# Whole kernel, hand-scheduled over five engine queues: gated cross-attention, top-6 routing with capacity lists, streamed expert and shared FFN with split-precision matmuls

A Trainium2 kernel in raw Bass, reviewed for correctness before it was run.

## The reference

~~~python
import numpy as np
import jax
import jax.numpy as jnp
def _softmax(x, axis=-1):
    return jax.nn.softmax(x, axis=axis)
def _gelu(x):
    return jax.nn.gelu(x, approximate=True)
def _silu(x):
    return jax.nn.silu(x)
def _sigmoid(x):
    return jax.nn.sigmoid(x)
def _layernorm(x, axis=-1, eps=1e-05):
    m = jnp.mean(x, axis=axis, keepdims=True)
    v = jnp.var(x, axis=axis, keepdims=True)
    return (x - m) / jnp.sqrt(v + eps)
def _scatter_add(tgt, idx, src, axis=0):
    return tgt.at[idx].add(src)
def _segment_sum(src, seg, n):
    return jax.ops.segment_sum(src, seg, n)
kernel_name = 'mk_flamingo_gated_d1_seqx_r4_f1c723'
def setup_inputs(seed: int=0):
    np.random.seed(seed)
    _w = jnp.asarray
    def _rec_inputs():
        import jax
        import jax.numpy as jnp
        _rk = jax.random.key(seed)
        x = 7.22e-05 + 1 * jax.random.normal(jax.random.fold_in(_rk, 1), (4, 512, 512), jnp.float32)
        _lenS = 512 - jax.random.randint(jax.random.fold_in(_rk, 7), (4,), 0, max(1, 512 // 4) + 1, jnp.int32)
        _lenS2 = 512 - jax.random.randint(jax.random.fold_in(_rk, 8), (4,), 0, max(1, 512 // 4) + 1, jnp.int32)
        _ctx_1024P = jax.random.normal(jax.random.fold_in(_rk, 11), (4, 16, 256), jnp.float32)
        _ctx_1024c = jax.random.dirichlet(jax.random.fold_in(_rk, 511), 0.3 * jnp.ones((16,), jnp.float32), (4, 512))
        _ctx_1024t = jnp.einsum('bsk,bkd->bsd', _ctx_1024c, _ctx_1024P)
        _ctx_1024t = _ctx_1024t * jax.lax.rsqrt(jnp.mean(jnp.square(_ctx_1024t)) + 1e-12) * 0.953939
        ctx_1024 = 2.81802e-05 + 1.00001 * (_ctx_1024t + 0.3 * jax.random.normal(jax.random.fold_in(_rk, 611), (4, 512, 256), jnp.float32))
        _g = jax.random.normal(jax.random.fold_in(_rk, 9001), (2, 1), jnp.float32)
        _g = jnp.sign(_g) * jnp.maximum(jnp.abs(_g), 1.0) + (_g == 0) * 1.0
        g_xattn = _g[0]
        g_ffn = _g[1]
        return (x, ctx_1024, g_xattn, g_ffn)
    x, ctx_1024, g_xattn, g_ffn = _rec_inputs()
    def _L0_xattn_setup():
        import jax, jax.numpy as jnp
        import numpy as np
        key = jax.random.key(seed)
        ks = jax.random.split(key, 6)
        B, L, N, C, D = (8, 128, 512, 256, 128)
        return {'teacher_logits': jax.random.normal(ks[0], (B, L, N), dtype=jnp.float32), 'teacher_features': jax.random.normal(ks[1], (B, N, C), dtype=jnp.float32), 'Wq': jax.random.normal(ks[2], (D, C), dtype=jnp.float32) * (1.0 / np.sqrt(C)), 'bq': jnp.zeros((D,), dtype=jnp.float32), 'Wk': jax.random.normal(ks[3], (D, C), dtype=jnp.float32) * (1.0 / np.sqrt(C)), 'bk': jnp.zeros((D,), dtype=jnp.float32)}
    _L0_xattn_all = _L0_xattn_setup()
    _L0_xattn_in = {k: v for k, v in _L0_xattn_all.items() if k in ('Wq', 'bq', 'Wk', 'bk')}
    del _L0_xattn_all
    def _L0_ffn_setup():
        import jax, jax.numpy as jnp
        import numpy as np
        H = 512
        F = 352
        E = 64
        TOP_K = 6
        CAP = 128
        SCALE = 1.0
        F_SH = 2 * F
        B, S = (1, 512)
        key = jax.random.key(seed)
        ks = jax.random.split(key, 8)
        s = 0.02
        return {'hidden_states': jax.random.normal(ks[0], (B, S, H), jnp.float32), 'gate_w': jax.random.normal(ks[1], (E, H), jnp.float32) * s, 'w_gate': jax.random.normal(ks[2], (E, H, F), jnp.float32) * s, 'w_up': jax.random.normal(ks[3], (E, H, F), jnp.float32) * s, 'w_down': jax.random.normal(ks[4], (E, F, H), jnp.float32) * s, 'sh_gate': jax.random.normal(ks[5], (F_SH, H), jnp.float32) * s, 'sh_up': jax.random.normal(ks[6], (F_SH, H), jnp.float32) * s, 'sh_down': jax.random.normal(ks[7], (H, F_SH), jnp.float32) * s}
    _L0_ffn_all = _L0_ffn_setup()
    _L0_ffn_in = {k: v for k, v in _L0_ffn_all.items() if k in ('gate_w', 'w_gate', 'w_up', 'w_down', 'sh_gate', 'sh_up', 'sh_down')}
    del _L0_ffn_all
    return {'x': x, 'ctx_1024': ctx_1024, 'g_xattn': g_xattn, 'g_ffn': g_ffn, 'L0_xattn_Wq': _L0_xattn_in['Wq'], 'L0_xattn_bq': _L0_xattn_in['bq'], 'L0_xattn_Wk': _L0_xattn_in['Wk'], 'L0_xattn_bk': _L0_xattn_in['bk'], 'L0_ffn_gate_w': _L0_ffn_in['gate_w'], 'L0_ffn_w_gate': _L0_ffn_in['w_gate'], 'L0_ffn_w_up': _L0_ffn_in['w_up'], 'L0_ffn_w_down': _L0_ffn_in['w_down'], 'L0_ffn_sh_gate': _L0_ffn_in['sh_gate'], 'L0_ffn_sh_up': _L0_ffn_in['sh_up'], 'L0_ffn_sh_down': _L0_ffn_in['sh_down']}
def reference(x, ctx_1024, g_xattn, g_ffn, L0_xattn_Wq, L0_xattn_bq, L0_xattn_Wk, L0_xattn_bk, L0_ffn_gate_w, L0_ffn_w_gate, L0_ffn_w_up, L0_ffn_w_down, L0_ffn_sh_gate, L0_ffn_sh_up, L0_ffn_sh_down):
    import jax
    import jax.numpy as jnp
    def _L0_xattn_ref(teacher_logits, teacher_features, Wq, bq, Wk, bk):
        import jax, jax.numpy as jnp
        import numpy as np
        query = jnp.einsum('bnc,dc->bnd', teacher_features, Wq) + bq
        key = jnp.einsum('bnc,dc->bnd', teacher_features, Wk) + bk
        energy = jnp.einsum('bnd,bmd->bnm', query, key)
        attention = jax.nn.softmax(energy, axis=-1)
        x_m = jnp.einsum('bln,bmn->blm', teacher_logits, attention)
        return x_m
    def _L0_ffn_ref(hidden_states, gate_w, w_gate, w_up, w_down, sh_gate, sh_up, sh_down):
        import jax, jax.numpy as jnp
        import numpy as np
        H = 512
        F = 352
        E = 64
        TOP_K = 6
        CAP = 128
        SCALE = 1.0
        F_SH = 2 * F
        B, S = (1, 512)
        b, s, _ = hidden_states.shape
        x = hidden_states.reshape(-1, H)
        T = x.shape[0]
        logits = x.astype(jnp.float32) @ gate_w.astype(jnp.float32).T
        scores = jax.nn.softmax(logits, axis=-1)
        topk_w, topk_idx = jax.lax.top_k(scores, TOP_K)
        topk_w = topk_w * SCALE
        eid = topk_idx.reshape(-1)
        x_exp = jnp.repeat(x, TOP_K, axis=0)
        order = jnp.argsort(eid)
        eid_s = eid[order]
        counts = jnp.bincount(eid, length=E)
        starts = jnp.cumsum(counts) - counts
        pos = jnp.arange(T * TOP_K) - starts[eid_s]
        valid = pos < CAP
        pos_c = jnp.where(valid, pos, CAP)
        buf = jnp.zeros((E, CAP + 1, H), x.dtype).at[eid_s, pos_c].set(x_exp[order])
        g = jax.nn.silu(jnp.einsum('ech,ehf->ecf', buf, w_gate))
        u = jnp.einsum('ech,ehf->ecf', buf, w_up)
        d = jnp.einsum('ecf,efh->ech', g * u, w_down)
        out_s = jnp.where(valid[:, None], d[eid_s, pos_c], 0.0)
        out_exp = jnp.zeros_like(out_s).at[order].set(out_s)
        y = jnp.einsum('tkh,tk->th', out_exp.reshape(T, TOP_K, H), topk_w)
        y = y.astype(x.dtype).reshape(b, s, H)
        gs = jax.nn.silu(hidden_states @ sh_gate.T)
        us = hidden_states @ sh_up.T
        y = y + gs * us @ sh_down.T
        return y
    x = x + jnp.tanh(g_xattn[0]) * _L0_xattn_ref(_layernorm(x, axis=-1), ctx_1024, L0_xattn_Wq, L0_xattn_bq, L0_xattn_Wk, L0_xattn_bk)
    x = x + jnp.tanh(g_ffn[0]) * _L0_ffn_ref(_layernorm(x, axis=-1), L0_ffn_gate_w, L0_ffn_w_gate, L0_ffn_w_up, L0_ffn_w_down, L0_ffn_sh_gate, L0_ffn_sh_up, L0_ffn_sh_down)
    return x
_drawn_inputs = setup_inputs
def setup_inputs(seed=0):
    import zlib
    import numpy as np
    out = dict(_drawn_inputs(seed))
    spreads = {'L0_xattn_bq': (0.0, 0.1), 'L0_xattn_bk': (0.0, 2.0)}
    factors = {'L0_ffn_gate_w': 8.0,
     'L0_ffn_w_gate': 8.0,
     'L0_ffn_w_up': 8.0,
     'L0_ffn_w_down': 8.0,
     'L0_ffn_sh_gate': 8.0,
     'L0_ffn_sh_up': 8.0,
     'L0_ffn_sh_down': 8.0}
    for name, (base, spread) in spreads.items():
        noise = np.random.default_rng([zlib.crc32(name.encode()), seed]).standard_normal(out[name].shape)
        drawn = base * np.exp(spread * noise) if base else spread * noise
        out[name] = jnp.asarray(drawn.astype(out[name].dtype))
    for name, factor in factors.items():
        out[name] = (out[name] * factor).astype(out[name].dtype)
    return out
~~~

## The kernel

A first version; none has passed the check yet.

The kernel computes the gated attention block and the gated MoE block in one program. Each engine's instructions are recorded in a queue, and every semaphore token comes from a running count. Operands of the large matmuls are split into a float32r high part and a float32r remainder, and three products are summed to stay close to fp32. Token lists per expert come from repeated top-8 rounds over keys. Expert rows are gathered from a DRAM scratch, and results are added into `y` by accumulating DMAs while the next weights stream in.

~~~python
import concourse.bass as bass
from concourse import mybir
from contextlib import ExitStack
P = 128
B, L, H, C, D = 4, 512, 512, 256, 128
T = B * L
E, F, TOPK, CAP = 64, 352, 6, 128
NT = T // P
NTB = L // P
FSH = 2 * F
ROW = H + E
GU = 4 * F
WALL = 2 * GU + 3 * H
ROWS = T + P
EPS = 1e-5
FP = mybir.dt.float32
FR = mybir.dt.float32r
I32 = mybir.dt.int32
ALU = mybir.AluOpType
ACT = mybir.ActivationFunctionType
AX = mybir.AxisListType
FOUND = -2.0e38
ABSENT = 3.0e38
FKS = [128, 128, F - 256]
def plan_jobs():
    jobs = []
    lead = 7
    tiles = list(range(NT))
    for t in tiles[:lead]:
        jobs += [("s", t, 0), ("s", t, 1)]
    rest = tiles[lead:]
    for e in range(E):
        jobs.append(("e", e))
        if rest and e % 7 == 3:
            t = rest.pop(0)
            jobs += [("s", t, 0), ("s", t, 1)]
    assert not rest
    return jobs, 2 * lead
class Queue:
    def __init__(self, book):
        self.book, self.steps, self.seen = book, [], {}
    def wait(self, *toks):
        for tok in toks:
            if tok is None:
                continue
            name, val = tok
            if self.seen.get(name, 0) < val:
                self.seen[name] = val
                sem = self.book.sem(name)
                self.steps.append(lambda eng, s=sem, v=val: eng.wait_ge(s, v))
    def do(self, fn, tag=None, by=1):
        if tag is None:
            self.steps.append(fn)
            return None
        tok = self.book.tick(tag, by)
        sem = self.book.sem(tag)
        self.steps.append(lambda eng: fn(eng).then_inc(sem, by))
        return tok
    def replay(self, eng):
        for s in self.steps:
            s(eng)
class Book:
    def __init__(self, nc, ctx):
        self.nc, self.ctx, self.sems, self.count = nc, ctx, {}, {}
    def sem(self, name):
        if name not in self.sems:
            self.sems[name] = self.ctx.enter_context(self.nc.semaphore(name))
        return self.sems[name]
    def tick(self, name, by):
        self.count[name] = self.count.get(name, 0) + by
        return (name, self.count[name])
def build(nc, x, ctxt, gx, gf, wq, bq, wk, bk, gw, wg, wu, wd, sg, su, sd, cst, y, rows):
    ctx = ExitStack()
    book = Book(nc, ctx)
    sp, act, pe, dve, pool = (Queue(book) for _ in range(5))
    def sb(stack, name, shape, dt=FP):
        return stack.enter_context(nc.sbuf_tensor(name, shape, dt))
    cs = sb(ctx, "cs", [P, 128 + 16 + 1])
    ident, ktab, pcol = cs[:, 0:128], cs[:, 128:144], cs[:, 144:145]
    SWH = [sb(ctx, f"SWH{s}", [P, WALL], FR) for s in range(2)]
    SWL = [sb(ctx, f"SWL{s}", [P, WALL], FR) for s in range(2)]
    RW = [sb(ctx, f"RW{s}", [P, WALL]) for s in range(2)]
    idx = sb(ctx, "idx", [P, E], I32)
    tg2 = sb(ctx, "tg2", [P, 4])
    tgx, tgf = tg2[:, 2:3], tg2[:, 3:4]
    tiny = sb(ctx, "tiny", [P, 64])
    PS = [ctx.enter_context(nc.psum_tensor(f"PS{i}", [P, 512], FP)) for i in range(8)]
    actx = ExitStack()
    xs = [sb(actx, f"xs{i}", [P, NTB, H]) for i in range(2)]
    cx = sb(actx, "cx", [P, 2, L])
    wqs = sb(actx, "wqs", [P, 2, D])
    wks = sb(actx, "wks", [P, 2, D])
    bqk = sb(actx, "bqk", [P, 2])
    gws = sb(actx, "gws", [P, 4, E])
    lnx = sb(actx, "lnx", [P, NTB, H])
    lTh = sb(actx, "lTh", [P, 4, L], FR)
    lTl = sb(actx, "lTl", [P, 4, L], FR)
    QT = sb(actx, "QT", [P, L])
    KT = sb(actx, "KT", [P, L])
    At = sb(actx, "At", [P, NTB, L])
    ATh = sb(actx, "ATh", [P, 4, L], FR)
    ATl = sb(actx, "ATl", [P, 4, L], FR)
    l2T = sb(actx, "l2T", [P, 4, P])
    r2 = sb(actx, "r2", [P, NTB, ROW])
    st = sb(actx, "st", [P, 2, NTB, 6])
    mv = sb(actx, "mv", [P, 2, NTB, 2])
    rs = sb(actx, "rs", [P, 2, 4, NTB])
    sm = sb(actx, "sm", [P, 8, NTB])
    v8 = sb(actx, "v8", [P, 2, 8])
    mr = sb(actx, "mr", [P, E])
    KM = sb(actx, "KM", [P, 8, 2 * E])
    keyT = sb(actx, "keyT", [P, 1024])
    LA = sb(actx, "LA", [P, P])
    L2 = sb(actx, "L2", [E, 2 * P])
    LF = sb(actx, "LF", [E, P])
    t12 = sb(actx, "t12", [P, 2, E])
    actx.close()
    WH, WL = [None, None], [None, None]
    WH[0], WL[0] = sb(ctx, "WH0", [P, WALL], FR), sb(ctx, "WL0", [P, WALL], FR)
    NXG = 3
    XG = [sb(ctx, f"XG{i}", [P, ROW]) for i in range(NXG)]
    xTh = [sb(ctx, f"xTh{i}", [P, 512], FR) for i in range(2)]
    xTl = [sb(ctx, f"xTl{i}", [P, 512], FR) for i in range(2)]
    sg_ = [sb(ctx, f"sgl{i}", [P, F]) for i in range(1)]
    hg = [sb(ctx, f"hg{i}", [P, F]) for i in range(1)]
    hTh = [sb(ctx, f"hTh{i}", [P, 384], FR) for i in range(1)]
    hTl = [sb(ctx, f"hTl{i}", [P, 384], FR) for i in range(1)]
    ob = [sb(ctx, f"ob{i}", [P, H]) for i in range(2)]
    WH[1], WL[1] = sb(ctx, "WH1", [P, WALL], FR), sb(ctx, "WL1", [P, WALL], FR)
    f32 = lambda ap: ap.bitcast(FP)
    dma = lambda q, out, in_, tag, **kw: q.do(lambda g: g.dma_start(out, in_, **kw), tag, 16)
    def load_x(b):
        sp.wait(x_free.get(b - 2), stored.get(b - 2))
        x_in[b] = dma(sp, xs[b % 2][:, :, :], x[b].rearrange("(i p) n -> p i n", p=P), f"in_x{b % 2}")
    def load_ctx(b):
        sp.wait(ctx_free.get(b - 1))
        c_in[b] = dma(sp, cx[:, :, :], ctxt[b].rearrange("(k p) n -> p k n", p=P), "in_ctx")
    x_in, c_in, x_free, ctx_free, stored = {}, {}, {}, {}, {}
    load_x(0)
    load_ctx(0)
    for o, i in ((wqs, wq), (wks, wk)):
        w_in = dma(sp, o[:, :, :], i.rearrange("(k p) d -> p k d", p=P), "in_w")
    w_in = dma(sp, bqk[:, 0:1], bq, "in_w")
    w_in = dma(sp, bqk[:, 1:2], bk, "in_w")
    cst_in = dma(act, cs[:, :], cst, "in_cst")
    g_in = dma(act, tg2[:, 0:1], gx.to_broadcast([P, 1]), "in_g")
    g_in = dma(act, tg2[:, 1:2], gf.to_broadcast([P, 1]), "in_g")
    gw_in = dma(act, gws[:, :, :], gw.rearrange("(p k) e -> p k e", k=4), "in_gw")
    load_x(1)
    raw_in, raw_free = {}, {}
    def unit(u):
        return slice({"G": 0, "U": GU, "D": 2 * GU}[u], {"G": GU, "U": 2 * GU, "D": WALL}[u])
    def load_raw(n, u):
        t = RW[n % 2]
        sp.wait(*raw_free.get((n - 2, u), ()))
        if n < 2:
            cols = slice(n * F, (n + 1) * F)
            g_, u_, d_ = sg[:, cols], su[:, cols], sd[n * F:(n + 1) * F, :]
        else:
            g_, u_, d_ = wg[n - 2], wu[n - 2], wd[n - 2]
        tag = f"raw{u}{n % 2}"
        if u in "GU":
            src = (g_ if u == "G" else u_).rearrange("(p k) f -> p k f", k=4)
            tok = dma(sp, t[:, unit(u)].rearrange("p (k f) -> p k f", k=4), src, tag)
        else:
            o = 2 * GU
            dma(sp, t[:, o:o + 2 * H].rearrange("p (k n) -> p k n", k=2),
                d_[0:256, :].rearrange("(k p) n -> p k n", p=P), tag)
            tok = dma(sp, t[0:FKS[2], o + 2 * H:o + 3 * H], d_[256:F, :], tag)
        raw_in[n, u] = tok
    for n in range(2):
        for u in "GUD":
            load_raw(n, u)
    set_ready, set_freed = {}, {}
    def pieces(u):
        if u in "GU":
            s = unit(u)
            return [(P, s.start, s.stop)]
        o = 2 * GU
        return [(P, o, o + 2 * H), (FKS[2], o + 2 * H, o + 3 * H)]
    def dest(n):
        return (SWH[n], SWL[n]) if n < 2 else (WH[n % 2], WL[n % 2])
    def split_high(q, n, u, what):
        h, _ = dest(n)
        q.wait(raw_in[n, u], *set_freed.get((n - 2, u), ()))
        for np_, a, b in pieces(u):
            if q is act:
                fn = lambda g, np_=np_, a=a, b=b: g.activation(h[0:np_, a:b], RW[n % 2][0:np_, a:b], ACT.Copy)
            else:
                fn = lambda g, np_=np_, a=a, b=b: g.tensor_copy(h[0:np_, a:b], RW[n % 2][0:np_, a:b])
            tok = q.do(fn, what)
        return tok
    def split_low(q, n, u, high, what):
        h, l = dest(n)
        q.wait(raw_in[n, u], *set_freed.get((n - 2, u), ()), high)
        for np_, a, b in pieces(u):
            tok = q.do(lambda g, np_=np_, a=a, b=b: g.tensor_tensor(
                l[0:np_, a:b], RW[n % 2][0:np_, a:b], f32(h[0:np_, a:b]), ALU.subtract), what)
        raw_free[n, u] = (tok,)
        set_ready[n, u] = (high, tok)
    for n in range(2):
        for u in "GUD":
            hi = split_high(pool, n, u, "pool_wh")
            split_low(pool, n, u, hi, "pool_wl")
    for e in range(2):
        for u in "GUD":
            load_raw(2 + e, u)
    act.wait(g_in)
    tg_ready = act.do(lambda g: g.activation(tg2[:, 2:4], tg2[:, 0:2], ACT.Tanh), "act_tg")
    vr = dve.do(lambda g: g.memset(v8[:, 1, :], ABSENT), "dve_vr")
    nh = pool.do(lambda g: g.memset(rs[:, 0, 3, :], -0.5), "pool_nh")
    nh = pool.do(lambda g: g.memset(rs[:, 1, 3, :], -0.5), "pool_nh")
    ps_free = [() for _ in range(8)]
    def norm_stats(w, src, src_toks, b):
        dve.wait(*src_toks)
        for i in range(NTB):
            s = dve.do(lambda g, i=i: g.bn_stats(st[:, w, i, :], src[:, i, :]), "dve_st")
        dve.wait(s)
        for i in range(NTB):
            s = dve.do(lambda g, i=i: g.bn_aggr(mv[:, w, i, :], st[:, w, i, :]), "dve_mv")
        pool.wait(s, nh)
        ve, r, t = (rs[:, w, k, :] for k in range(3))
        s = pool.do(lambda g: g.tensor_scalar(ve, mv[:, w, :, 1], EPS, None, ALU.add), "pool_rs")
        pool.wait(s)
        s = pool.do(lambda g: g.tensor_tensor(r, ve, rs[:, w, 3, :], ALU.pow), "pool_rs")
        pool.wait(s)
        s = pool.do(lambda g: g.tensor_tensor(t, r, r, ALU.mult), "pool_rs")
        pool.wait(s)
        s = pool.do(lambda g: g.tensor_tensor(t, t, ve, ALU.mult), "pool_rs")
        pool.wait(s)
        s = pool.do(lambda g: g.tensor_scalar(t, t, -0.5, 1.5, ALU.mult, ALU.add), "pool_rs")
        pool.wait(s)
        s = pool.do(lambda g: g.tensor_tensor(r, r, t, ALU.mult), "pool_rs")
        return s
    ln_free, ln_done, T_use = {}, {}, [0]
    def layer1(b):
        r = norm_stats(0, xs[b % 2], [x_in[b]], b)
        dve.wait(r, ln_free.get(b - 1))
        for i in range(NTB):
            s = dve.do(lambda g, i=i: g.tensor_scalar(lnx[:, i, :], xs[b % 2][:, i, :], mv[:, 0, i, 0:1],
                                                      rs[:, 0, 1, i:i + 1], ALU.subtract, ALU.mult), "dve_ln")
        ln_done[b] = s
    def t_bank():
        k = T_use[0] % 2
        T_use[0] += 1
        return k
    lT_ready, xm_done = {}, {}
    def transpose_ln(b):
        pe.wait(ln_done[b], cst_in)
        for i in range(NTB):
            k = t_bank()
            pe.wait(*ps_free[k])
            for c in range(4):
                fn = lambda g, i=i, c=c, k=k: g.transpose(PS[k][:, c * P:(c + 1) * P],
                                                          lnx[:, i, c * P:(c + 1) * P], ident)
                s = pe.do(fn, "pe_tx" if c == 3 else None)
            act.wait(s, xm_done.get(b - 1))
            dst = lambda t, i=i: t[:, :, i * P:(i + 1) * P]
            src = PS[k][:, :].rearrange("p (c m) -> p c m", c=4)
            hi = act.do(lambda g, i=i, src=src: g.activation(dst(lTh), src, ACT.Copy), "act_lT") if False else \
                act.do(lambda g, i=i, src=src: g.activation(lTh[:, :, i * P:(i + 1) * P], src, ACT.Copy), "act_lT")
            dve.wait(s, hi, xm_done.get(b - 1))
            lo = dve.do(lambda g, i=i, src=src: g.tensor_tensor(
                lTl[:, :, i * P:(i + 1) * P], src, f32(lTh[:, :, i * P:(i + 1) * P]), ALU.subtract), "dve_lT")
            ps_free[k] = (hi, lo)
        ln_free[b] = s
        lT_ready[b] = (hi, lo)
    qk_ready, en_done, at_ready, at_free, AT_ready = {}, {}, {}, {}, {}
    def project(b):
        pe.wait(c_in[b], w_in)
        toks = []
        for k, (w, o) in enumerate(((wqs, QT), (wks, KT))):
            bank = 6 + k
            pe.wait(*ps_free[bank])
            for c in range(2):
                s = pe.do(lambda g, w=w, c=c, bank=bank: g.matmul(PS[bank][:, :], w[:, c, :], cx[:, c, :],
                                                                  start=(c == 0), stop=(c == 1)),
                          "pe_pj" if c == 1 else None)
            act.wait(s, w_in, en_done.get(b - 1))
            t = act.do(lambda g, k=k, o=o, bank=bank: g.activation(o[:, :], PS[bank][:, :], ACT.Identity,
                                                                   bias=bqk[:, k:k + 1]), "act_qk")
            ps_free[bank] = (t,)
        ctx_free[b] = s
        qk_ready[b] = t
    def energy(b):
        pe.wait(qk_ready[b])
        for m in range(NTB):
            bank = 2 + m % 2
            pe.wait(*ps_free[bank])
            s = pe.do(lambda g, m=m, bank=bank: g.matmul(PS[bank][:, :], QT[:, m * P:(m + 1) * P], KT[:, :],
                                                         start=True, stop=True), "pe_en")
            dve.wait(s)
            t = dve.do(lambda g, m=m, bank=bank: g.tensor_reduce(sm[:, 0, m:m + 1], PS[bank][:, :], AX.X,
                                                                 ALU.max, negate=True), "dve_mx")
            act.wait(s, t, at_free.get(b - 1))
            a = act.do(lambda g, m=m, bank=bank: g.activation(At[:, m, :], PS[bank][:, :], ACT.Exp,
                                                              bias=sm[:, 0, m:m + 1], accum_out=sm[:, 1, m:m + 1]),
                       "act_ex")
            ps_free[bank] = (a,)
            dve.wait(a)
            t = dve.do(lambda g, m=m: g.reciprocal(sm[:, 2, m:m + 1], sm[:, 1, m:m + 1]), "dve_rc")
            dve.wait(t)
            t = dve.do(lambda g, m=m: g.tensor_scalar(At[:, m, :], At[:, m, :], sm[:, 2, m:m + 1], None,
                                                      ALU.mult), "dve_at")
            at_ready[b, m] = t
        en_done[b] = s
    def transpose_at(b):
        for m in range(NTB):
            k = t_bank()
            pe.wait(at_ready[b, m], *ps_free[k])
            for c in range(4):
                fn = lambda g, m=m, c=c, k=k: g.transpose(PS[k][:, c * P:(c + 1) * P],
                                                          At[:, m, c * P:(c + 1) * P], ident)
                s = pe.do(fn, "pe_ta" if c == 3 else None)
            src = PS[k][:, :].rearrange("p (c m) -> p c m", c=4)
            act.wait(s, xm_done.get(b - 1))
            hi = act.do(lambda g, m=m, src=src: g.activation(ATh[:, :, m * P:(m + 1) * P], src, ACT.Copy), "act_AT")
            dve.wait(s, hi)
            lo = dve.do(lambda g, m=m, src=src: g.tensor_tensor(
                ATl[:, :, m * P:(m + 1) * P], src, f32(ATh[:, :, m * P:(m + 1) * P]), ALU.subtract), "dve_AT")
            ps_free[k] = (hi, lo)
        at_free[b] = s
        AT_ready[b] = (hi, lo)
    x2_ready, ystore = {}, {}
    def mix(b):
        pe.wait(*AT_ready[b], *lT_ready[b])
        xb = xs[b % 2]
        for i in range(NTB):
            bank = 4 + i % 2
            pe.wait(*ps_free[bank])
            n = 0
            for c in range(4):
                for a, w in ((lTh, ATh), (lTh, ATl), (lTl, ATh)):
                    s = pe.do(lambda g, i=i, c=c, a=a, w=w, bank=bank, n=n: g.matmul(
                        PS[bank][:, :], a[:, c, i * P:(i + 1) * P], w[:, c, :], start=(n == 0), stop=(n == 11)),
                        "pe_xm" if n == 11 else None)
                    n += 1
            dve.wait(s, tg_ready)
            t = dve.do(lambda g, i=i, bank=bank: g.scalar_tensor_tensor(
                out=xb[:, i, :], in0=PS[bank][:, :], scalar=tgx, in1=xb[:, i, :], op0=ALU.mult, op1=ALU.add),
                "dve_x2")
            ps_free[bank] = (t,)
        xm_done[b] = s
        x2_ready[b] = t
        act.wait(t)
        stored[b] = dma(act, y[b * L:(b + 1) * L, :].rearrange("(i p) n -> p i n", p=P), xb[:, :, :], "out_x2")
    rowst, l2free, key_done = {}, [None], {}
    def layer2(b):
        r = norm_stats(1, xs[b % 2], [x2_ready[b]], b)
        dve.wait(r, rowst.get(b - 1), l2use.get(b - 1))
        for i in range(NTB):
            s = dve.do(lambda g, i=i: g.tensor_scalar(
                r2[:, i, 0:H].rearrange("p (k m) -> p k m", k=4),
                xs[b % 2][:, i, :].rearrange("p (m k) -> p k m", k=4), mv[:, 1, i, 0:1],
                rs[:, 1, 1, i:i + 1], ALU.subtract, ALU.mult), "dve_l2")
            l2_ready[b, i] = s
        x_free[b] = s
    l2_ready, l2use = {}, {}
    def route(b):
        for i in range(NTB):
            tile = b * NTB + i
            k = t_bank()
            pe.wait(l2_ready[b, i], *ps_free[k])
            for c in range(4):
                s = pe.do(lambda g, i=i, c=c, k=k: g.transpose(PS[k][:, c * P:(c + 1) * P],
                                                               r2[:, i, c * P:(c + 1) * P], ident),
                          "pe_t2" if c == 3 else None)
            act.wait(s, l2free[0])
            t = act.do(lambda g, k=k: g.activation(l2T[:, :, :], PS[k][:, :].rearrange("p (c m) -> p c m", c=4),
                                                   ACT.Copy), "act_l2")
            ps_free[k] = (t,)
            l2use[b] = s
            bank = 6 + i % 2
            pe.wait(t, gw_in, *ps_free[bank])
            for c in range(4):
                s = pe.do(lambda g, c=c, bank=bank: g.matmul(PS[bank][:, 0:E], l2T[:, c, :], gws[:, c, :],
                                                             start=(c == 0), stop=(c == 3)),
                          "pe_lg" if c == 3 else None)
            l2free[0] = s
            lg = PS[bank][:, 0:E]
            dve.wait(s, vr, score_free[0])
            t = dve.do(lambda g, lg=lg: g.max(v8[:, 0, :], lg), "dve_v8")
            dve.wait(t)
            dve.do(lambda g: g.tensor_scalar(sm[:, 3, 0:1], v8[:, 0, 0:1], -1.0, None, ALU.mult), "dve_nm")
            t = dve.do(lambda g: g.tensor_copy(v8[:, 1, 0:TOPK], v8[:, 0, 0:TOPK]), "dve_nm")
            act.wait(s, t, rowst.get(b - 1))
            a = act.do(lambda g, i=i, lg=lg: g.activation(r2[:, i, H:ROW], lg, ACT.Exp, bias=sm[:, 3, 0:1],
                                                          accum_out=sm[:, 4, 0:1]), "act_sc")
            dve.wait(t, a)
            t = dve.do(lambda g, lg=lg: g.match_replace(mr[:, :], v8[:, 1, :], lg, FOUND), "dve_mr")
            ps_free[bank] = (a, t)
            dve.wait(t, cst_in)
            key_done[tile] = dve.do(lambda g, tile=tile: g.tensor_scalar(
                KM[:, tile % 8, (tile // 8) * E:(tile // 8 + 1) * E], mr[:, :], FOUND, ktab[:, tile:tile + 1],
                ALU.is_equal, ALU.mult), "dve_km")
            dve.wait(a)
            t = dve.do(lambda g: g.reciprocal(sm[:, 5, 0:1], sm[:, 4, 0:1]), "dve_rr")
            dve.wait(t, tg_ready)
            t = dve.do(lambda g, i=i: g.tensor_scalar(r2[:, i, H:ROW], r2[:, i, H:ROW], sm[:, 5, 0:1], tgf,
                                                      ALU.mult, ALU.mult), "dve_sc")
            score_free[0] = t
        act.wait(t)
        rowst[b] = dma(act, rows[b * L:(b + 1) * L, :].rearrange("(i p) n -> p i n", p=P), r2[:, :, :], "out_rows")
    score_free = [None]
    layer1(0)
    project(0)
    transpose_ln(0)
    energy(0)
    for b in range(B):
        if b + 1 < B:
            load_ctx(b + 1)
            layer1(b + 1)
            project(b + 1)
        transpose_at(b)
        mix(b)
        if b + 1 < B:
            energy(b + 1)
        layer2(b)
        if b + 2 < B:
            load_x(b + 2)
        if b + 1 < B:
            transpose_ln(b + 1)
        route(b)
    act.wait(rowst[B - 1], ln_free[B - 1])
    z = act.do(lambda g: g.activation(lnx[:, 0:2, :], cs[:, 0:1].unsqueeze(2).to_broadcast([P, 2, H]), ACT.Copy,
                                      scale=0.0), "act_z")
    act.wait(z)
    ystore = dma(act, y[T:ROWS, :], lnx[:, 0, :], "out_z")
    ystore = dma(act, rows[T:ROWS, 0:H], lnx[:, 0, :], "out_z")
    ystore = dma(act, rows[T:ROWS, H:ROW], lnx[:, 1, 0:E], "out_z")
    pe.wait(key_done[NT - 1])
    key_ps = []
    for k in range(2):
        bank = 6 + k
        pe.wait(*ps_free[bank])
        for j in range(4):
            s = pe.do(lambda g, k=k, j=j, bank=bank: g.transpose(PS[bank][:, j * P:(j + 1) * P],
                                                                 KM[:, 4 * k + j, :], ident),
                      "pe_kt" if j == 3 else None)
        key_ps.append(s)
    for k in range(2):
        dve.wait(key_ps[k])
        t = dve.do(lambda g, k=k: g.tensor_copy(keyT[:, k * 512:(k + 1) * 512], PS[6 + k][:, :]), "dve_kt")
        ps_free[6 + k] = (t,)
    rounds = []
    last = [t]
    def round_of(src, out, r, more):
        def go():
            dve.wait(last[0])
            t = dve.do(lambda g: g.max(out[:, r * 8:(r + 1) * 8], src), "dve_rd")
            if more:
                dve.wait(t)
                t = dve.do(lambda g: g.match_replace(src, out[:, r * 8:(r + 1) * 8], src, 0.0), "dve_rd")
            last[0] = t
        return go
    for r in range(16):
        rounds.append((2.2, round_of(keyT[:, :], LA[:, :], r, r < 15)))
    def join():
        dve.wait(last[0])
        dve.do(lambda g: g.tensor_copy(L2[:, 0:P], LA[0:E, :]), "dve_jn")
        last[0] = dve.do(lambda g: g.tensor_copy(L2[:, P:2 * P], LA[E:P, :]), "dve_jn")
    rounds.append((0.4, join))
    for r in range(16):
        rounds.append((0.7, round_of(L2[:, :], LF[:, :], r, r < 15)))
    idx_ready = [None]
    def finish_lists():
        bank = 0
        pe.wait(last[0], *ps_free[bank])
        s = pe.do(lambda g: g.transpose(PS[bank][:, 0:E], LF[:, :], ident[0:E, 0:E]), "pe_ix")
        dve.wait(s)
        src = PS[bank][:, 0:E]
        dve.do(lambda g: g.tensor_scalar(t12[:, 0, :], src, 0.0, pcol, ALU.is_equal, ALU.mult), "dve_ix")
        t = dve.do(lambda g: g.tensor_scalar(t12[:, 1, :], src, -1.0, float(T), ALU.mult, ALU.add), "dve_ix")
        ps_free[bank] = (t,)
        dve.wait(t)
        idx_ready[0] = dve.do(lambda g: g.tensor_tensor(idx[:, :], t12[:, 0, :], t12[:, 1, :], ALU.add), "dve_ix")
    a_done = [at_free[B - 1], xm_done[B - 1], l2free[0], l2use[B - 1], key_ps[1], qk_ready[B - 1], z,
              score_free[0], key_done[NT - 1], x_free[B - 1], stored[B - 1], rowst[B - 1], ystore,
              AT_ready[B - 1][0], AT_ready[B - 1][1], gw_in, w_in, cst_in]
    jobs, lead = plan_jobs()
    NJ = len(jobs)
    job_of = {j[1]: n for n, j in enumerate(jobs) if j[0] == "e"}
    src_no, srcs = [], []
    for j in jobs:
        if j[0] == "e" or j[2] == 0:
            srcs.append(j)
        src_no.append(len(srcs) - 1)
    first_use = {}
    for n, s in enumerate(src_no):
        first_use.setdefault(s, n)
    xg_ready, xg_free, xT_ready, xT_free = {}, {}, {}, {}
    gu_done, h_ready, h_T, hT_ready, hT_free, d_done, ob_ready, acc_tok = {}, {}, {}, {}, {}, {}, {}, {}
    acc_chain = [None]
    ob_n = [0]
    d_free = {}
    for q in (act, dve, pool):
        q.wait(*a_done)
    PS_X, PS_H, PS_D = 0, 1, (6, 7)
    def gather(s):
        kind, k = srcs[s][0:2]
        pool.wait(*xg_free.get(s - NXG, ()), *(rowst[b] for b in range(B)), ystore)
        tag = f"xg{s % NXG}"
        if kind == "e":
            pool.wait(idx_ready[0])
            xg_ready[s] = pool.do(lambda g: g.indirect_dma_start(
                out=XG[s % NXG][:, :], out_offset=None, in_=rows[:, :],
                in_offset=bass.IndirectOffsetOnAxis(ap=idx[:, k:k + 1], axis=0)), tag, 16)
        else:
            xg_ready[s] = dma(pool, XG[s % NXG][:, :], rows[k * P:(k + 1) * P, :], tag)
    def x_transposes(s):
        pe.wait(xg_ready[s], *ps_free[PS_X])
        for c in range(4):
            t = pe.do(lambda g, c=c: g.transpose(PS[PS_X][:, c * P:(c + 1) * P],
                                                 XG[s % NXG][:, c * P:(c + 1) * P], ident),
                      "pe_tg" if c == 3 else None)
        xg_free[s] = (t,)
        act.wait(t, xT_free.get(s - 2))
        hi = act.do(lambda g: g.activation(xTh[s % 2][:, :], PS[PS_X][:, :], ACT.Copy), "act_xT")
        xT_ready[s] = (hi, t)
    def x_low(s):
        hi, t = xT_ready[s]
        dve.wait(t, hi, xT_free.get(s - 2))
        lo = dve.do(lambda g: g.tensor_tensor(xTl[s % 2][:, :], PS[PS_X][:, :], f32(xTh[s % 2][:, :]),
                                              ALU.subtract), "dve_xT")
        ps_free[PS_X] = (hi, lo)
        xT_ready[s] = (hi, lo)
    def wset(n):
        j = jobs[n]
        return j[2] if j[0] == "s" else 2 + j[1]
    def up(n):
        s, w = src_no[n], wset(n)
        wh, wl = dest(w)
        bg, bu = 2 + 2 * (n % 2), 3 + 2 * (n % 2)
        pe.wait(*xT_ready[s], *ps_free[bg], *ps_free[bu], *set_ready[w, "G"], *set_ready[w, "U"])
        h, l = xTh[s % 2], xTl[s % 2]
        k = 0
        for c in range(4):
            for a, w_ in ((h, wh), (h, wl), (l, wh)):
                for bank, o in ((bg, 0), (bu, GU)):
                    k += 1
                    t = pe.do(lambda g, a=a, w_=w_, c=c, bank=bank, o=o, k=k: g.matmul(
                        PS[bank][:, 0:F], a[:, c * P:(c + 1) * P], w_[:, o + c * F:o + (c + 1) * F],
                        start=(k <= 2), stop=(k > 22)), "pe_gu" if k == 24 else None)
        gu_done[n] = t
        if n + 1 == NJ or src_no[n + 1] != s:
            xT_free[s] = t
        for u in "GU":
            set_freed[w, u] = (t,)
    def silu(n):
        bg = 2 + 2 * (n % 2)
        act.wait(gu_done[n], h_ready.get(n - 1))
        t = act.do(lambda g: g.activation(sg_[0][:, :], PS[bg][:, 0:F], ACT.Silu), "act_si")
        return t
    def gate(n, si):
        bg, bu = 2 + 2 * (n % 2), 3 + 2 * (n % 2)
        dve.wait(gu_done[n], si, h_T.get(n - 1))
        t = dve.do(lambda g: g.tensor_tensor(hg[0][:, :], PS[bu][:, 0:F], sg_[0][:, :], ALU.mult), "dve_hg")
        h_ready[n] = t
        ps_free[bg] = (t,)
        ps_free[bu] = (t,)
    def h_transposes(n):
        pe.wait(h_ready[n], *ps_free[PS_H])
        for c in range(3):
            m = FKS[c]
            t = pe.do(lambda g, c=c, m=m: g.transpose(PS[PS_H][0:m, c * P:(c + 1) * P],
                                                      hg[0][:, c * P:c * P + m], ident),
                      "pe_th" if c == 2 else None)
        h_T[n] = t
    def h_high(n):
        act.wait(h_T[n], d_done.get(n - 1))
        act.do(lambda g: g.activation(hTh[0][:, 0:256], PS[PS_H][:, 0:256], ACT.Copy), "act_hT")
        hi = act.do(lambda g: g.activation(hTh[0][0:FKS[2], 256:384], PS[PS_H][0:FKS[2], 256:384], ACT.Copy),
                    "act_hT")
        return hi
    def h_low(n, hi):
        dve.wait(h_T[n], hi, d_done.get(n - 1))
        dve.do(lambda g: g.tensor_tensor(hTl[0][:, 0:256], PS[PS_H][:, 0:256], f32(hTh[0][:, 0:256]),
                                         ALU.subtract), "dve_hT")
        lo = dve.do(lambda g: g.tensor_tensor(hTl[0][0:FKS[2], 256:384], PS[PS_H][0:FKS[2], 256:384],
                                              f32(hTh[0][0:FKS[2], 256:384]), ALU.subtract), "dve_hT")
        ps_free[PS_H] = (hi, lo)
        hT_ready[n] = (hi, lo)
    def down(n):
        w, s = wset(n), src_no[n]
        wh, wl = dest(w)
        bank = PS_D[s % 2]
        first = jobs[n][0] == "e" or jobs[n][2] == 0
        final = jobs[n][0] == "e" or jobs[n][2] == 1
        pe.wait(*hT_ready[n], *set_ready[w, "D"])
        if first:
            pe.wait(*ps_free[bank])
        k = 0
        for c in range(3):
            m = FKS[c]
            o = 2 * GU + c * H
            for a, w_ in ((hTh[0], wh), (hTh[0], wl), (hTl[0], wh)):
                k += 1
                t = pe.do(lambda g, a=a, w_=w_, c=c, m=m, o=o, k=k: g.matmul(
                    PS[bank][:, :], a[0:m, c * P:(c + 1) * P], w_[0:m, o:o + H],
                    start=(k == 1 and first), stop=(k == 9 and final)), "pe_dn" if k == 9 else None)
        d_done[n] = t
        set_freed[w, "D"] = (t,)
    def scale_out(n):
        if not (jobs[n][0] == "e" or jobs[n][2] == 1):
            return
        s = src_no[n]
        i = ob_n[0]
        ob_n[0] += 1
        wcol = XG[s % NXG][:, H + jobs[n][1]:H + jobs[n][1] + 1] if jobs[n][0] == "e" else tgf
        act.wait(d_done[n], acc_tok.get(i - 2), xg_ready[s])
        t = act.do(lambda g: g.activation(ob[i % 2][:, :], PS[PS_D[s % 2]][:, :], ACT.Copy, scale=wcol), "act_ob")
        ps_free[PS_D[s % 2]] = (t,)
        xg_free[s] = (*xg_free[s], t)
        ob_ready[n] = (i, t)
    def accumulate(n):
        if n not in ob_ready:
            return
        i, t = ob_ready[n]
        pool.wait(t, acc_chain[0], *(stored[b] for b in range(B)), ystore)
        if jobs[n][0] == "e":
            e = jobs[n][1]
            tok = pool.do(lambda g: g.indirect_dma_start(
                out=y[:, :], out_offset=bass.IndirectOffsetOnAxis(ap=idx[:, e:e + 1], axis=0),
                in_=ob[i % 2][:, :], in_offset=None, compute_op=ALU.add), "acc", 16)
        else:
            k = jobs[n][1]
            tok = dma(pool, y[k * P:(k + 1) * P, :], ob[i % 2][:, :], "acc", accum_op=ALU.add)
        acc_chain[0] = tok
        acc_tok[i] = tok
    ahead = [(e, u) for e in range(E) for u in ("G", "U", "D")]
    ahead.sort(key=lambda k: (job_of[k[0]] - (0 if k[1] == "D" else 1), k[0]))
    per_step = 3 * E / (NJ - lead)
    def may(e, u, n):
        if e < 2:
            return n >= lead - 4 if e == 0 else n >= lead - 1
        return job_of[e - 2] + (1 if u == "D" else 0) <= n - 1
    def must(e, u, n):
        return n >= job_of[e] - (0 if u == "D" else 1)
    gathered = [0]
    def gather_to(n):
        while gathered[0] < len(srcs) and first_use[gathered[0]] <= n + 2:
            s = gathered[0]
            if s - NXG >= 0 and first_use[s - NXG] > n - 2 and n >= 0:
                pass
            if srcs[s][0] == "e" and idx_ready[0] is None:
                return
            if s - NXG >= 0 and scale_pending(s - NXG):
                return
            gather(s)
            gathered[0] += 1
    def scale_pending(s):
        lastn = max(n for n in range(first_use[s], min(first_use[s] + 2, NJ)) if src_no[n] == s)
        return lastn not in ob_ready
    gather_to(0)
    x_transposes(0)
    x_low(0)
    done_units = 0
    for n in range(NJ + 1):
        todo = []
        while ahead and n < NJ:
            e, u = ahead[0]
            if not may(e, u, n):
                assert not must(e, u, n), (e, u, n)
                break
            if not must(e, u, n) and done_units >= per_step * (n - lead + 4):
                break
            todo.append(ahead.pop(0))
            done_units += 1
        hi_h = h_high(n - 1) if n >= 1 else None
        if n >= 1:
            h_low(n - 1, hi_h)
        if n < NJ:
            up(n)
        def split(k):
            e, u = k
            if n < lead and e == 0:
                hi = split_high(pool, 2 + e, u, "pool_wh")
                split_low(pool, 2 + e, u, hi, "pool_wl")
            else:
                if e == 1:
                    for q in (act, dve):
                        q.wait(idx_ready[0])
                hi = split_high(act, 2 + e, u, "act_wh")
                split_low(dve, 2 + e, u, hi, "dve_wl")
            if e + 2 < E:
                load_raw(2 + e + 2, u)
        room = 4.6
        while rounds and (room > 0 or n == lead - 2):
            cost, go = rounds.pop(0)
            go()
            room -= cost
        if not rounds and idx_ready[0] is None:
            finish_lists()
        half = (len(todo) * 2 + 2) // 3
        for k in todo[:half]:
            split(k)
        if n < NJ:
            si = silu(n)
            gate(n, si)
        if n + 1 < NJ and src_no[n + 1] != src_no[n]:
            gather_to(n)
            x_transposes(src_no[n + 1])
            x_low(src_no[n + 1])
        if n >= 1:
            down(n - 1)
        if n < NJ:
            h_transposes(n)
        for k in todo[half:]:
            split(k)
        if n >= 1:
            scale_out(n - 1)
        gather_to(n)
        if n >= 1:
            accumulate(n - 1)
    pool.wait(acc_chain[0])
    with nc.Block() as block:
        @block.sync
        def _(g):
            sp.replay(g)
        @block.scalar
        def _(g):
            act.replay(g)
        @block.tensor
        def _(g):
            pe.replay(g)
        @block.vector
        def _(g):
            dve.replay(g)
        @block.gpsimd
        def _(g):
            pool.replay(g)
    ctx.close()
def kernel(x, ctx_1024, g_xattn, g_ffn, L0_xattn_Wq, L0_xattn_bq, L0_xattn_Wk, L0_xattn_bk, L0_ffn_gate_w,
           L0_ffn_w_gate, L0_ffn_w_up, L0_ffn_w_down, L0_ffn_sh_gate, L0_ffn_sh_up, L0_ffn_sh_down):
    import numpy as np
    import concourse.bacc as bacc
    from concourse import mybir as mb
    from concourse.bass_utils import run_bass_kernel_spmd
    nc = bacc.Bacc("TRN2", target_bir_lowering=False, num_devices=1)
    cst = np.zeros((P, 145), np.float32)
    cst[:, 0:128] = np.eye(P, dtype=np.float32)
    for t in range(NT):
        cst[:, 128 + t] = T - (P * t + np.arange(P))
    cst[:, 144] = np.arange(P)
    c = np.ascontiguousarray
    arrays = {
        "x": c(x), "ctxt": c(np.transpose(np.asarray(ctx_1024), (0, 2, 1))),
        "gx": c(np.asarray(g_xattn).reshape(1, 1)), "gf": c(np.asarray(g_ffn).reshape(1, 1)),
        "wq": c(np.asarray(L0_xattn_Wq).T), "bq": c(np.asarray(L0_xattn_bq).reshape(D, 1)),
        "wk": c(np.asarray(L0_xattn_Wk).T), "bk": c(np.asarray(L0_xattn_bk).reshape(D, 1)),
        "gw": c(np.asarray(L0_ffn_gate_w).T), "wg": c(L0_ffn_w_gate), "wu": c(L0_ffn_w_up), "wd": c(L0_ffn_w_down),
        "sg": c(np.asarray(L0_ffn_sh_gate).T), "su": c(np.asarray(L0_ffn_sh_up).T),
        "sd": c(np.asarray(L0_ffn_sh_down).T), "cst": cst,
    }
    args = [nc.dram_tensor(f"i_{n}", a.shape, mb.dt.from_np(a.dtype), kind="ExternalInput").ap()
            for n, a in arrays.items()]
    y = nc.dram_tensor("o_y", (ROWS, H), FP, kind="ExternalOutput").ap()
    rows = nc.dram_tensor("rows", (ROWS, ROW), FP, kind="Internal").ap()
    build(nc, *args, y, rows)
    r = run_bass_kernel_spmd(nc, [{f"i_{n}": a for n, a in arrays.items()}], core_ids=[0])
    return r.results[0]["o_y"][0:T].reshape(B, L, H)
~~~

## The check

The check is the build for the chip, then a run in the instruction-level simulator with its race detector on. The run must end, and the outputs must be finite and agree with the reference within bounds. The ways it can end:

A. it passes
B. a data race: two accesses to the same memory (SBUF, PSUM or DRAM) that nothing orders, a PSUM bank conflict among them
C. a semaphore race: a wait that different increments can meet, or an increment or clear that is not ordered with a wait and can change what the wait sees
D. deadlock or hang: instructions wait on each other for ever, whether the build finds the cycle, the simulator stops, or the run times out
E. NaN or inf turns up in an output or on the way
F. wrong values: finite, but they differ from the reference by more than the check allows
G. a read of memory that was never written or still holds another tile's data, or an access out of bounds
H. the build refuses the kernel: no space, an operand or instruction that the hardware rules do not allow, or a check of the builder such as low-precision accumulation
I. the chip stops the program with an error

## The review, before the run

**SBUF overlay (highest risk).** `actx.close()` lets the FFN buffers reuse attention memory.
- The permanent part is about 105.6 KB, the attention part about 99.7 KB and the FFN part about 94.7 KB. The peak is about 205.3 KB, under the roughly 208 KiB that the Trainium skill (SBUF) calls usable.
- Act, dve and pool all pass `q.wait(*a_done)` before they write FFN buffers. PE writes only PSUM, and SP then writes only `RW`.
- `stored[B-1]` and `rowst[B-1]` are running totals of 64, so they cover every batch.
- `WL1` reaches offset 94720 and overlaps `keyT` (about 93024 to 97120), which the list rounds still use. Its first writer is expert 1, behind `q.wait(idx_ready[0])`. Rounds drain near n=7 and expert 1 splits at n=13, so the token exists.

**DMA semaphores with several transfers.**
- `in_w`, `in_g`, `out_z` and the two-part `rawD` are waited on only at their totals.
- `out_x2` is waited on at 16 and 32 by `load_x`. The next store comes after `mix`, which follows `layer1(b+2)` on DVE. That step needs the load issued behind this wait, so no later increment can fill the count.
- `acc` is chained by `acc_chain`, so the value for `i-2` is unambiguous.
- `xg{s%3}` is reused only after the PE and Act readers in `xg_free`.

**Deadlock.** Every wait names a token recorded earlier, and queues replay in order, so recording order is a valid execution.
- `gather_to` was traced. Source 9 is held at the middle of n=14, released after `scale_out(13)`, and needed at n=15.
- With NJ=96 and lead=14, `may` holds wherever `must` does: `job_of[e]-job_of[e-2] >= 2`.

**Weight buffers.** `set_freed[(n-2,u)]` exists when a split for e>=2 is recorded. G/U are held back to step `job_of[e-2]+1` and D to +2, both enforced by `may`. `raw_free` follows the low pass, which follows the high pass.

**PSUM.**
- Wherever Act and DVE read one bank they are ordered: `dve.wait(s, hi)`, Exp after the negated max, `match_replace` after Exp.
- Gate reads `bu` after Silu has read `bg`.
- `up` keeps two groups in two banks (`start=(k <= 2)`, `stop=(k > 22)`).
- `down` keeps a shared pair open in a bank that nothing else touches until `scale_out`.

**Same-engine hazards.** `bn_stats`/`bn_aggr`, the max/`match_replace` rounds, the reciprocal then scale, the Pool `pow` chain and the Pool high/low split each carry a wait.

**Single buffers.** `hg`, `sgl`, `hTh` and `hTl` wait on `h_T`, `h_ready` and `d_done` of job n-1.

**Layout.**
- `r2` stores feature 4m+k at k·128+m, and weights load as `(p k) f`; these agree.
- Attention contracts over the softmax axis, as the reference does.
- Keys `T - token` are positive and unique. The top 128 are the first 128 tokens, which matches CAP.
- Empty slots index `T+p`, whose rows are zeroed, so no index repeats within one scatter.

**Uninitialised reads.** The third down-projection chunk uses 96 partitions everywhere. `KM` gets all 16 tiles. `rows` and `y` are written in full before gather or accumulate.

**Numerics.** Three-term splits lose only the low·low product. Logits are plain fp32. The 6th-to-7th gap should be far above the error, so routing flips should be rare. Normalisation has a Newton step after `pow`.

**Least trusted.** Operand legality: `ALU.pow` in a Pool `tensor_tensor`, float32r outputs from Pool, float32r matmuls with K=96, and `ACT.Copy` with a per-partition scale. Nothing on the Trainium skill pages forbids these. The precision argument also needs float32r writes to round the high part the way the matmul reads it.

Chances: A 0.56, B 0.07, C 0.04, D 0.04, E 0.03, F 0.10, G 0.03, H 0.11, I 0.02.

Forecast: A.

## The result

The version passed the check.

## Why

The pass shows that the program builds, ends, raises no race and stays within bounds. No earlier try and no run with a part left out is shown, so the reasons below come from the code.

**Overlay.** After `actx.close()` the FFN buffers start where the attention buffers started. Without padding, the permanent part is 105,556 bytes per partition and the attention part 99,656, about 205.2 KB together. `q.wait(*a_done)` on act, dve and pool covers the last users of the attention tensors, the list buffers aside. PE writes only PSUM, and SP from then on writes only `RW`, which lies outside the overlay. The zero DMAs read `lnx`, which lies under `WL[0]`; `ystore` covers them, and it is in `a_done`, on which Pool waits before Pool first writes there.

**Lists under `WL1`.** `WL1` spans offsets 77,312 to 94,720 and `keyT` starts near 93,000, so they overlap. `LA`, `L2`, `LF` and `t12` lie above `WL1`. Recording order protects `keyT`.
- With `room = 4.6` and cost 2.2, three first-level rounds go in per step, so n=0 to 4 take 15.
- Step 5 takes the last one, `join` and three second-level rounds. Step 6 takes seven and step 7 the last six, then calls `finish_lists`.
- `may` holds expert 1 back with `n >= lead - 1`, which is n=13.

In `join`, `dve.wait(last[0])` makes DVE wait for the last `keyT` reader, so a DVE write at n=13 comes after it. `Queue.wait` skips a `None` token. If expert 1 had been split before step 7, `q.wait(idx_ready[0])` would have vanished without notice, and before step 5, where `join` is recorded, the write could have destroyed keys (not run).

**Deadlock.** Each wait names a token recorded earlier and each queue replays in order, so the recording order is one valid execution. The risk moves to waits that are missing because `.get` returned nothing. In the batch loop the producers are recorded first: `mix(b)` before `transpose_ln(b + 1)`, `transpose_at(b)` before `energy(b + 1)`, `layer2(b)` before `load_x(b + 2)`.

**Gather slots.** `scale_pending` keeps a gather from being recorded before the slot's last reader is in `xg_free`. Source 9 reuses the slot of source 6, whose last job is n=13. It is held in the middle of n=14, recorded at that step's end after `scale_out(13)`, and used in the middle of n=15. Without the guard it would be recorded in the middle of n=14, and its wait would lack the ScalarE token of job 13. That job is shared and scales by `tgf`, so no read of the slot would be missed there; for an expert source the missing token would stand for ScalarE's read of the slot (not run).

**DMA counts.** Where a tag can have several transfers in flight at once, it is awaited at a total that needs all of them. `acc` adds are chained through `acc_chain`, so the value for i-2 cannot be met by a later add. The chain also keeps the read-modify-writes of `y` apart.

**Lists and layout.** Keys run from 2048 down to 1, so no real key equals the empty value 0. The largest 128 are the earliest tokens. The mean load is 2048·6/64 = 192, above CAP, so the cut is used. Empty slots point at `T + p`, distinct rows already zeroed. `r2` holds feature 4m+k at k·128+m, which matches the `(p k) f` loads.

**Numerics.** Each split product keeps high·high, high·low and low·high, and the router logits are plain fp32. The pass shows the combined error is small enough. It does not tell whether three products are necessary, how close any token came to a routing flip, or how float32r is rounded.

## On a chip

The pass leaves open whether the chip's float32r split, Pool `pow` and activation tables keep routing on the same experts; the Trainium skill's page on ScalarE activation LUTs gives `exp` a measured error of up to 165 ULP on trn2 for inputs in [1,2). The code's Newton step and fp32 logits narrow that risk, but no chip run is shown.

## The review in hindsight

The forecast was right. The deciding step was "Every wait names a token recorded earlier, and queues replay in order", backed by the overlay offsets and the trace of source 9, which together speak against a deadlock, a clash in the overlay and an early gather into source 9's slot.

One argument is right but can be made more exact. For `WL1` over `keyT` the review leans on the wait for `idx_ready[0]`. By the offsets, ScalarE's `WH1` touches no list buffer, and DVE already waits in `join` for the last `keyT` reader. What counts is that expert 1 is recorded at n=13 and the lists are done by n=7. The review gives both numbers and concludes that the token exists; it does not spell out that `Queue.wait` drops a `None` token, which is why that matters.

The places marked least trusted, operand legality above all, were accepted by the build and the simulator. The condition it set on float32r rounding stays unproved, since the pass shows only the final error.

## What to carry to other kernels

When a host script records per-engine queues with counted tokens, backward-only waits leave no cycle among the recorded waits, so look next for waits that are missing because a lookup returned nothing. For each reused buffer, work out byte offsets and the step at which the first new writer is recorded against the last old access, and find the wait that orders the two. For accumulating DMAs, check that each add is ordered after the full count of any earlier add to the same bytes and that no index repeats within one transfer.
